# A change to a kernel

A Trainium2 kernel in Tile for eight cores. Each change is traced through the code before it is run; then its result is given, and at the end why.

## The inputs

From the reference program:

~~~python
kernel_name = 'mk_prb_d1_jaxref_r8_455eb1'
~~~

The reference program's inputs, by name, type and shape, before any split over the cores:

~~~text
L0_attn_hidden_states: bfloat16 [1, 1024, 512]
L0_attn_in_proj_w: bfloat16 [18560, 512]
L0_attn_conv_w: bfloat16 [10240, 1, 4]
L0_attn_conv_b: bfloat16 [10240]
L0_attn_dt_bias: bfloat16 [128]
L0_attn_A_log: bfloat16 [128]
L0_attn_D: bfloat16 [128]
L0_attn_norm_w: bfloat16 [8192]
L0_attn_out_proj_w: bfloat16 [512, 8192]
L0_ffn_c1_w: bfloat16 [16, 512]
L0_ffn_c2_w: bfloat16 [1792, 16]
L0_ffn_w1: bfloat16 [1792, 512]
L0_ffn_w2t: bfloat16 [1792, 512]
~~~

## The kernel

This version passes the check below.

~~~python
import concourse.bass as bass
import concourse.tile as tile
from concourse import mybir
from concourse.kernels.custom_comms.mesh import (
    tile_mesh_allgather_device,
    tile_mesh_reducescatter_device,
)
ALL8 = ("core_a", "core_b", "hbm")
BF = mybir.dt.bfloat16
F32 = mybir.dt.float32
ACT = mybir.ActivationFunctionType
ALU = mybir.AluOpType
AX = mybir.AxisListType
P = 128
HID = 512
T = 1024
NC_ = T // P
KK = HID // P
H = 16
HD = 64
DIN = 8192
GRP = 1024
INT = 224
PIECES = (2, 2, 2, 2)
LOOK = 2
GLOOK = 2
def input_shard_spec():
    return {
        "L0_attn_dt_bias": (ALL8,),
        "L0_attn_A_log": (ALL8,),
        "L0_attn_D": (ALL8,),
        "L0_attn_norm_w": (ALL8,),
        "L0_attn_out_proj_w": (None, ALL8),
        "L0_ffn_c2_w": (ALL8, None),
        "L0_ffn_w1": (ALL8, None),
        "L0_ffn_w2t": (ALL8, None),
    }
def kernel(tc, ins, outs):
    nc = tc.nc
    x_d = ins["L0_attn_hidden_states"]
    w_d = ins["L0_attn_in_proj_w"]
    cw_d = ins["L0_attn_conv_w"]
    cb_d = ins["L0_attn_conv_b"]
    out = outs[0]
    pid = nc.sync.partition_id()
    with (
        tc.sbuf_pool(name="const", bufs=1) as cst,
        tc.sbuf_pool(name="raw", bufs=1) as rawp,
        tc.sbuf_pool(name="work", bufs=2) as wk,
        tc.psum_pool(name="ps", bufs=2) as ps,
    ):
        def psA(shape, name, dt=F32):
            return ps.tile(shape, dt, name=name, tag="A", bufs=3)
        def psY(shape, name):
            return ps.tile(shape, F32, name=name, tag="Y", bufs=3)
        def psT(shape, name, dt=BF):
            return ps.tile(shape, dt, name=name, tag="T", bufs=2)
        def r2(shape, name):
            return rawp.tile(shape, BF, name=name, tag="r2", bufs=8)
        ET = mybir.EngineType
        with tc.manual_schedule(engines={ET.SP, ET.Activation}):
            nc.scalar.preload_act_table_set("natural_log_exp_and_others")
            xin = []
            def load_x(g, eng):
                t_ = wk.tile([P, 2, HID], BF, name="xin", tag="xin", bufs=4)
                eng.dma_start(out=t_[:], in_=x_d[0, g * 2 * P:(g + 1) * 2 * P, :].rearrange("(c p) k -> p c k", p=P))
                xin.append(t_)
            load_x(0, nc.scalar)
            load_x(1, nc.scalar)
            wdc = rawp.tile([32, HID], BF, name="wdc")
            wb = r2([P, 2, HID], "wb")
            wxT = cst.tile([P, KK, GRP], BF, name="wxT")
            for k in range(KK):
                nc.sync.dma_start_transpose(out=wxT[:, k, :], in_=w_d[bass.ds(pid * GRP + DIN, GRP), k * P:(k + 1) * P])
            load_x(2, nc.sync)
            load_x(3, nc.sync)
            for i in range(2):
                nc.sync.dma_start(out=wb[:, i, :], in_=w_d[bass.ds(pid * P + (2 * DIN + 1024 * i), P), :])
            nc.sync.dma_start(out=wdc[0:16, :], in_=w_d[bass.ds(pid * H + (2 * DIN + 2048), H), :])
            nc.sync.dma_start(out=wdc[16:32, :], in_=ins["L0_ffn_c1_w"][:, :])
            cwx = cst.tile([P, 8, 4], BF, name="cwx")
            cwb = cst.tile([P, 2, 4], BF, name="cwb")
            cbb = cst.tile([P, 2], BF, name="cbb")
            cbx = cst.tile([P, 8], BF, name="cbx")
            wgT = cst.tile([P, KK, GRP], BF, name="wgT")
            wbT = cst.tile([P, KK, 2, P], BF, name="wbT")
            nc.sync.dma_start(
                out=cwx[:],
                in_=cw_d[bass.ds(pid * GRP, GRP), 0, :].rearrange("(p q) k -> p q k", q=8),
            )
            nc.sync.dma_start(out=cbx[:], in_=cb_d[bass.ds(pid * GRP, GRP)].rearrange("(p q) -> p q", q=8))
            for i in range(2):
                nc.sync.dma_start(out=cwb[:, i, :], in_=cw_d[bass.ds(pid * P + (DIN + 1024 * i), P), 0, :])
                nc.sync.dma_start(out=cbb[:, i:i + 1], in_=cb_d[bass.ds(pid * P + (DIN + 1024 * i), P)].unsqueeze(1))
            for i in range(2):
                nc.sync.dma_start_transpose(out=wbT[:, :, i, :], in_=wb[:, i, :])
            c2 = rawp.tile([112, 2, 2, 16], BF, name="c2")
            for i in range(2):
                nc.sync.dma_start(out=c2[:, :, i, :], in_=ins["L0_ffn_c2_w"].rearrange("(q p) k -> p q k", q=2))
            for k in range(KK):
                nc.sync.dma_start_transpose(out=wgT[:, k, :], in_=w_d[bass.ds(pid * GRP, GRP), k * P:(k + 1) * P])
            w1T = cst.tile([P, KK, INT], BF, name="w1T")
            for k in range(KK):
                nc.sync.dma_start_transpose(out=w1T[:, k, :], in_=ins["L0_ffn_w1"][:, k * P:(k + 1) * P])
            w2 = cst.tile([112, 2, HID], BF, name="w2")
            nc.sync.dma_start(out=w2[:], in_=ins["L0_ffn_w2t"].rearrange("(q p) k -> p q k", q=2))
            wo = [r2([P, GRP], "wo") for _ in range(4)]
            for mb in range(4):
                nc.sync.dma_start(out=wo[mb][:], in_=ins["L0_attn_out_proj_w"][mb * P:(mb + 1) * P, :])
            xres = cst.tile([P, NC_, HID // 8], BF, name="xres")
            nc.sync.dma_start(out=xres[:], in_=x_d[0, :, bass.ds(pid * (HID // 8), HID // 8)].rearrange("(c p) k -> p c k", p=P))
            nw = cst.tile([P, 8], BF, name="nw")
            nc.sync.dma_start(out=nw[:], in_=ins["L0_attn_norm_w"].rearrange("(p q) -> p q", q=8))
        with tc.manual_schedule(engines={ET.Pool, ET.DVE}):
            onesf = cst.tile([P, P], F32, name="onesf")
            nc.vector.memset(onesf[:], 1.0)
            onesb = cst.tile([P, P], BF, name="onesb")
            nc.vector.memset(onesb[:], 1.0)
            def tri(name, cmp, base, pat, mult, src, dt_):
                f = cst.tile([P, P], dt_, name=name)
                nc.gpsimd.affine_select(out=f[:], in_=src[:], compare_op=cmp, fill=0.0,
                                        base=base, pattern=[[pat, P]], channel_multiplier=mult)
                return f
            ident = tri("identb", ALU.is_equal, 0, -1, 1, onesb, BF)
            alog = cst.tile([P, H], BF, name="alog")
            dtb = cst.tile([P, H], BF, name="dtb")
            dD = cst.tile([P, H], BF, name="dD")
            for t_, nm in ((dtb, "L0_attn_dt_bias"), (alog, "L0_attn_A_log"), (dD, "L0_attn_D")):
                nc.gpsimd.dma_start(out=t_[:], in_=ins[nm][:].unsqueeze(0).broadcast_to([P, H]))
            le_f = tri("lef", ALU.is_ge, 0, 1, -1, onesf, F32)
            le_b = tri("leb", ALU.is_ge, 0, 1, -1, onesb, BF)
            gt_f = tri("gtf", ALU.is_gt, 0, -1, 1, onesf, F32)
            gt_b = tri("gtb", ALU.is_gt, 0, -1, 1, onesb, BF)
            mhalf = cst.tile([P, 2], F32, name="mhalf")
            nc.gpsimd.memset(mhalf[:, 0:1], -0.5)
            nc.gpsimd.memset(mhalf[:, 1:2], 0.5)
            eps = cst.tile([P, 1], F32, name="eps")
            nc.vector.memset(eps[:], 1e-5)
            leE = cst.tile([P, P, H], BF, name="leE")
            nc.gpsimd.tensor_copy(out=leE[:], in_=le_b[:].unsqueeze(2).broadcast_to([P, P, H]))
        def cp(eng, out, in_):
            if eng is nc.scalar:
                nc.scalar.copy(out=out, in_=in_)
            else:
                eng.tensor_copy(out=out, in_=in_)
        def transpose_group(srcs, dst, width=P, eng=None, rows=P):
            n = len(srcs)
            pt = psT([P, n, width], "ptr")
            for i, s in enumerate(srcs):
                nc.tensor.transpose(pt[0:rows, i, :], s, ident[0:s.shape[0], 0:s.shape[0]])
            cp(eng or nc.vector, dst, pt[0:rows])
        xnT = cst.tile([P, KK, T], BF, name="xnT")
        mvs = cst.tile([P, 2, 4, 2], F32, name="mvs")
        rss = cst.tile([P, 2, 4], F32, name="rss")
        def ln_stats(c):
            st = wk.tile([P, 6], F32, name="st")
            nc.vector.bn_stats(out=st[:], in_=xin[c // 2][:, c % 2, :])
            nc.vector.bn_aggr(out=mvs[:, c // 4, c % 4, :], in_=st[:])
        def ln_rstd(c, n=2):
            r = rss[:, c // 4, c % 4:c % 4 + n]
            nc.scalar.activation(out=r, in_=mvs[:, c // 4, c % 4:c % 4 + n, 1], func=ACT.Ln, bias=eps[:])
            nc.scalar.activation(out=r, in_=r, func=ACT.Exp, scale=-0.5)
        def ln_apply(c):
            xn = xin[c // 2][:, c % 2, :]
            nc.vector.tensor_scalar(out=xn, in0=xn, scalar1=mvs[:, c // 4, c % 4, 0:1],
                                    scalar2=rss[:, c // 4, c % 4:c % 4 + 1], op0=ALU.subtract, op1=ALU.mult)
        def ln_trans(c, eng=nc.scalar):
            xn = xin[c // 2][:, c % 2, :]
            transpose_group([xn[:, k * P:(k + 1) * P] for k in range(KK)],
                            xnT[:, :, c * P:(c + 1) * P], eng=eng)
        wdcT = cst.tile([P, KK, 32], BF, name="wdcT")
        PAD = 3
        bpre = cst.tile([P, 2, PAD + T], BF, name="bpre")
        nc.vector.memset(bpre[:, :, 0:PAD], 0.0)
        xpre = cst.tile([P, 2, 8 * (PAD + 512)], BF, name="xpre")
        def xp(q, th, a=0, b=PAD + 512):
            return xpre[:, th, q * (PAD + 512) + a:q * (PAD + 512) + b]
        nc.vector.memset(xpre[:, 0, :].rearrange("p (q t) -> p q t", q=8)[:, :, 0:PAD], 0.0)
        cwxf = cst.tile([P, 8, 4], F32, name="cwxf")
        cwbf = cst.tile([P, 2, 4], F32, name="cwbf")
        cbxf = cst.tile([P, 8], F32, name="cbxf")
        dgb = cst.tile([P, 2, 4, P], BF, name="dgb")
        BCT = cst.tile([P, 2, T], BF, name="BCT")
        Btok = cst.tile([P, NC_, P], BF, name="Btok")
        nc.vector.memset(dgb[:, 0], 0.0)
        def warm(n):
            wt = psY([P, 512], "warm")
            for _ in range(n):
                nc.tensor.matmul(wt[:], onesb[:], dgb[:, 0].rearrange("p k f -> p (k f)"), start=True, stop=True)
        def proj1(dst, lhs, th, eng):
            pp = psA([P, 512], "pp")
            for k in range(KK):
                nc.tensor.matmul(pp[:], lhs(k), xnT[:, k, th * 512:(th + 1) * 512],
                                 start=(k == 0), stop=(k == KK - 1))
            cp(eng, dst, pp[:])
        def proj_bc(i, th, eng):
            t0 = th * 512
            proj1(bpre[:, i, PAD + t0:PAD + t0 + 512], lambda k: wbT[:, k, i, :], th, eng)
        def proj_x(q, th, eng):
            proj1(xp(q, th, PAD), lambda k: wxT[:, k, :].rearrange("p (c q) -> p q c", q=8)[:, q, :], th, eng)
        z = cst.tile([P, NC_, H], F32, name="z")
        za = cst.tile([P, NC_, H], F32, name="za")
        dt = cst.tile([P, NC_, H], F32, name="dt")
        Ab = cst.tile([P, H], F32, name="Ab")
        a = cst.tile([P, NC_, H], F32, name="a")
        abf = cst.tile([P, NC_, H], BF, name="abf")
        edec = cst.tile([P, 3, NC_, H], F32, name="edec")
        uhl = cst.tile([P, NC_, 2, 16], BF, name="uhl")
        dtx = cst.tile([P, NC_, H, 8], BF, name="dtx")
        ex = cst.tile([P, NC_, H, 8], BF, name="ex")
        wx_ = cst.tile([P, NC_, H, 8], BF, name="wx_")
        sx = cst.tile([P, NC_, H, 8], BF, name="sx")
        dDx = cst.tile([P, H, 8], BF, name="dDx")
        zps = []
        def dt_proj():
            zp = psA([P, NC_, 32], "zp")
            zps.append(zp)
            for c in range(NC_):
                for k in range(KK):
                    nc.tensor.matmul(zp[:, c, :], xnT[:, k, c * P:(c + 1) * P], wdcT[:, k, :],
                                     start=(k == 0), stop=(k == KK - 1))
        def dt_chain1():
            zp = zps[0]
            nc.vector.tensor_tensor(out=z[:], in0=zp[:, :, 0:16], in1=dtb[:].unsqueeze(1).broadcast_to([P, NC_, H]),
                                    op=ALU.add)
            nc.vector.scalar_tensor_tensor(out=za[:], in0=z[:], scalar=-1.0, in1=z[:], op0=ALU.mult, op1=ALU.min)
            nc.scalar.activation(out=Ab[:], in_=alog[:], func=ACT.Exp)
            nc.scalar.activation(out=za[:], in_=za[:], func=ACT.Exp)
            nc.scalar.activation(out=za[:], in_=za[:], func=ACT.Ln, bias=1.0)
            nc.vector.tensor_copy(out=uhl[:, :, 0, :], in_=zp[:, :, 16:32])
            nc.vector.tensor_tensor(out=uhl[:, :, 1, :], in0=zp[:, :, 16:32], in1=uhl[:, :, 0, :], op=ALU.subtract)
        def dt_chain2():
            nc.vector.scalar_tensor_tensor(out=dt[:], in0=z[:], scalar=0.0, in1=za[:], op0=ALU.max, op1=ALU.add)
            nc.vector.scalar_tensor_tensor(out=a[:], in0=dt[:], scalar=-1.0,
                                           in1=Ab[:].unsqueeze(1).broadcast_to([P, NC_, H]),
                                           op0=ALU.mult, op1=ALU.mult)
            nc.vector.tensor_copy(out=abf[:], in_=a[:])
        def decays():
            cums = psA([P, 3, NC_ * H], "cums")
            af = a[:].rearrange("p c h -> p (c h)")
            nc.tensor.matmul(cums[:, 0, :], le_f[:], af, start=True, stop=True)
            nc.tensor.matmul(cums[:, 1, :], gt_f[:], af, start=True, stop=True)
            nc.tensor.matmul(cums[:, 2, :], onesf[:], af, start=True, stop=True)
            nc.scalar.activation(out=edec[:].rearrange("p s c h -> p s (c h)"), in_=cums[:], func=ACT.Exp)
        def expand():
            nc.vector.tensor_tensor(out=edec[:, 1], in0=edec[:, 1], in1=dt[:], op=ALU.mult)
            for t_, src in ((dtx, dt[:]), (ex, edec[:, 0]), (wx_, edec[:, 1]), (sx, edec[:, 2])):
                nc.gpsimd.tensor_copy(out=t_[:], in_=src.unsqueeze(3).broadcast_to([P, NC_, H, 8]))
            nc.gpsimd.tensor_copy(out=dDx[:], in_=dD[:].unsqueeze(2).broadcast_to([P, H, 8]))
        L = cst.tile([P, NC_, H, P], BF, name="L")
        Rs = {}
        def makeR(c, eng=nc.vector):
            R = wk.tile([P, P, H], BF, name="R", tag="r4", bufs=3)
            eng.tensor_tensor(out=R[:], in0=leE[:], in1=abf[:, c, :].unsqueeze(1).broadcast_to([P, P, H]),
                                    op=ALU.mult)
            Rs[c] = R
        def makeL(c, b):
            df = psY([P, 32, H], "df")
            nc.tensor.matmul(df[:].rearrange("p i h -> p (i h)"), gt_b[:],
                             Rs[c][:, b * 32:(b + 1) * 32, :].rearrange("p i h -> p (i h)"), start=True, stop=True)
            nc.scalar.activation(out=L[:, c, :, b * 32:(b + 1) * 32].rearrange("p h i -> p i h"),
                                 in_=df[:], func=ACT.Exp)
        def conv_consts(i):
            for t_, src in (((cwxf, cwx), (cbxf, cbx)), ((cwbf, cwb),))[i]:
                nc.vector.tensor_copy(out=t_[:], in_=src[:])
        def conv_diag_bc():
            for i in range(2):
                nc.gpsimd.tensor_tensor(out=dgb[:, i], in0=ident[:].unsqueeze(1).broadcast_to([P, 4, P]),
                                        in1=cwbf[:, i, :].unsqueeze(2).broadcast_to([P, 4, P]), op=ALU.mult)
        bcs = {}
        def conv_bc_pe(th, psum):
            t0 = th * 512
            for i in range(2):
                pp = psum([P, 512], "pp")
                for k in range(4):
                    nc.tensor.matmul(pp[:], dgb[:, i, k, :], bpre[:, i, t0 + k:t0 + k + 512],
                                     start=(k == 0), stop=(k == 3))
                bcs[th, i] = pp
        def conv_bc_act(th):
            t0 = th * 512
            for i in range(2):
                nc.scalar.activation(out=BCT[:, i, t0:t0 + 512], in_=bcs[th, i][:], func=ACT.Silu, bias=cbb[:, i:i + 1])
        def b_trans(th):
            nc.sync.dma_start_transpose(out=Btok[:, th * 4:(th + 1) * 4, :], in_=BCT[:, 0, th * 512:(th + 1) * 512])
        def conv_x(q, th, eng=nc.vector):
            if th == 0:
                nc.gpsimd.tensor_copy(out=xp(q, 1, 0, PAD), in_=xp(q, 0, 512))
            ta = wk.tile([P, 2, 512], BF, name="ta", tag="xin", bufs=4)
            tb = wk.tile([P, 2, 512], BF, name="tb", tag="xin", bufs=4)
            for k in range(4):
                one = dict(scalar2=cbxf[:, q:q + 1], op1=ALU.add) if k == 0 else dict(scalar2=None)
                eng.tensor_scalar(out=(ta if k < 2 else tb)[:, k % 2, :], in0=xp(q, th, k, k + 512),
                                  scalar1=cwxf[:, q, k:k + 1], op0=ALU.mult, **one)
            eng.tensor_tensor(out=ta[:], in0=ta[:], in1=tb[:], op=ALU.add)
            nc.gpsimd.tensor_tensor(out=xp(q, th, PAD), in0=ta[:, 0, :], in1=ta[:, 1, :], op=ALU.add)
        xtall = cst.tile([P, NC_, 8, P], BF, name="xtall")
        xts = [xtall[:, c].rearrange("p q (h d) -> p q h d", h=H) for c in range(NC_)]
        xcs = [wxT[:].rearrange("p c (q d) -> p c q d", q=8),
               xpre[:, 0, 0:4 * GRP].rearrange("p (c q d) -> p c q d", c=4, q=8)]
        dgx = {}
        NQ = 4
        def silu_x(q, th, src):
            nc.scalar.activation(out=xcs[th][:, :, q, :], in_=src, func=ACT.Silu, bias=cbx[:, q:q + 1])
        def conv_silu(c, th, nq=8):
            src = xpre[:, th, :].rearrange("p (q t) -> p q t", q=8)[:, 0:nq, PAD + c * P:PAD + (c + 1) * P]
            nc.scalar.activation(out=xcs[th][:, c, 0:nq, :], in_=src, func=ACT.Silu)
        def conv_diag(q):
            if q % 2 == 0:
                dgx[q // 2] = wk.tile([P, 2, 4, P], BF, name="dgx", tag="xin", bufs=4)
            nc.gpsimd.tensor_tensor(out=dgx[q // 2][:, q % 2], in0=ident[:].unsqueeze(1).broadcast_to([P, 4, P]),
                                    in1=cwxf[:, q, :].unsqueeze(2).broadcast_to([P, 4, P]), op=ALU.mult)
        def conv_pe(q, th):
            pp = psA([P, 4, P], "pp")
            for k in range(4):
                nc.tensor.matmul(pp[:].rearrange("p c d -> p (c d)"), dgx[q // 2][:, q % 2, k, :],
                                 xp(q, th, k, k + 512), start=(k == 0), stop=(k == 3))
            silu_x(q, th, pp[:])
        def x_trans(th, cs=range(4)):
            for c in cs:
                nc.sync.dma_start_transpose(out=xtall[:, th * 4 + c], in_=xcs[th][:, c].rearrange("p q d -> p (q d)"))
        uT = cst.tile([32, NC_, P], BF, name="uT")
        c2T = cst.tile([32, 2, 112], BF, name="c2T")
        woT = cst.tile([P, 8, HID], BF, name="woT")
        nwf = cst.tile([P, 8], F32, name="nwf")
        def ffn_weights():
            transpose_group([c2[:, q].rearrange("p i k -> p (i k)") for q in range(2)], c2T[:], width=112, rows=32)
            transpose_group([uhl[:, c].rearrange("p i k -> p (i k)") for c in range(NC_)], uT[:], rows=32,
                            eng=nc.scalar)
        def out_weights(qs):
            if 0 in qs:
                nc.vector.tensor_copy(out=nwf[:], in_=nw[:])
            for q in qs:
                pt = psT([P, 4, P], "ptr")
                for mb in range(4):
                    nc.tensor.transpose(pt[:, mb, :], wo[mb][:].rearrange("p (c q) -> p q c", q=8)[:, q, :], ident[:])
                nc.vector.tensor_scalar(out=woT[:, q, :], in0=pt[:].rearrange("p a b -> p (a b)"),
                                        scalar1=nwf[:, q:q + 1], scalar2=None, op0=ALU.mult)
        def bch(t_, n=8):
            return t_.unsqueeze(1).broadcast_to([P, n, H, 8])
        Ds = {c: {} for c in range(NC_)}
        piece_of = [(p, j, n) for p, n in enumerate(PIECES) for j in range(n)]
        state = {"part": None}
        def rms(c):
            D = Ds[c]
            ms = wk.tile([P, 1], F32, name="ms")
            rr = wk.tile([P, 2], F32, name="rr")
            nc.gpsimd.tensor_scalar(out=ms[:], in0=D["ssq"][:], scalar1=1.0 / GRP, scalar2=1e-5,
                                    op0=ALU.mult, op1=ALU.add)
            nc.gpsimd.tensor_tensor(out=rr[:], in0=ms[:].broadcast_to([P, 2]), in1=mhalf[:], op=ALU.pow)
            D["rr"] = rr
        def state_decay(c):
            if 0 < c < NC_ - 1:
                Sd = wk.tile([P, 8, H, 8], BF, name="Sd", bufs=1)
                nc.gpsimd.tensor_tensor(out=Sd[:], in0=Ds[c]["S"][:], in1=bch(sx[:, c]), op=ALU.mult)
                Ds[c]["Sd"] = Sd
        def cross(c):
            if c == 0:
                return
            t1 = wk.tile([P, 8, H, 8], BF, name="t1")
            for hf in range(2):
                cs = psY([P, 4, H, 8], "cs")
                qs = slice(hf * 4, (hf + 1) * 4)
                nc.tensor.matmul(cs[:].rearrange("p q h d -> p (q h d)"), BCT[:, 1, c * P:(c + 1) * P],
                                 Ds[c]["S"][:, qs].rearrange("p q h d -> p (q h d)"),
                                 start=True, stop=True)
                nc.vector.tensor_tensor(out=t1[:, qs], in0=cs[:], in1=bch(ex[:, c], 4), op=ALU.mult)
            Ds[c]["u"] = t1
        def cross_add(c):
            if c > 0:
                t1 = Ds[c]["u"]
                nc.vector.tensor_tensor(out=t1[:], in0=t1[:], in1=Ds[c]["Dx"], op=ALU.add)
        def ffn_scale(c):
            D = Ds[c]
            hs = wk.tile([P, INT], BF, name="hs")
            nc.vector.tensor_scalar(out=hs[:], in0=D["hm"][:], scalar1=D["rr"][:, 1:2], scalar2=None, op0=ALU.mult)
            D["hs"] = hs
        def new_state(c):
            if c == NC_ - 1:
                return
            D = Ds[c]
            Snew = wk.tile([P, 8, H, 8], BF, name="Sst")
            for hf in range(2):
                dS = psY([P, 512], "dS")
                qs = slice(hf * 4, (hf + 1) * 4)
                nc.tensor.matmul(dS[:], Btok[:, c, :], D["xw"][:, qs].rearrange("p q h d -> p (q h d)"),
                                 start=True, stop=True)
                nc.scalar.copy(out=Snew[:, qs].rearrange("p q h d -> p (q h d)"), in_=dS[:])
            Ds[c + 1]["S"] = Snew
        def state_add(c):
            if 0 < c < NC_ - 1:
                Snew = Ds[c + 1]["S"]
                nc.vector.tensor_tensor(out=Snew[:], in0=Snew[:], in1=Ds[c]["Sd"][:], op=ALU.add)
        def ydiag(c, hf):
            D = Ds[c]
            if hf == 0:
                D["y"] = wk.tile([P, 8, H, 8], BF, name="y")
            y = D["y"]
            Yd = psY([P, 8, 8, 8], "Yd")
            for h in range(8):
                nc.tensor.matmul(Yd[:, h], L[:, c, hf * 8 + h, :], D["xs"][:, :, hf * 8 + h, :],
                                 start=True, stop=True)
            hs = slice(hf * 8, (hf + 1) * 8)
            nc.scalar.copy(out=y[:, :, hs, :].rearrange("p q h d -> p h q d"), in_=Yd[:])
        def ygate(c):
            D = Ds[c]
            y = D["y"]
            nc.vector.tensor_tensor(out=y[:], in0=y[:], in1=(D["u"][:] if c > 0 else D["Dx"]), op=ALU.add)
            nc.vector.tensor_tensor(out=y[:], in0=y[:], in1=D["sg"][:], op=ALU.mult)
        def ysquare(c):
            D = Ds[c]
            sq = wk.tile([P, GRP], BF, name="sq", bufs=1)
            D["ssq"] = wk.tile([P, 1], F32, name="ssq")
            nc.scalar.activation(out=sq[:], in_=D["y"][:].rearrange("p q h d -> p (q h d)"), func=ACT.Square,
                                 accum_out=D["ssq"][:])
        def ytrans(c):
            D = Ds[c]
            yf = D["y"][:].rearrange("p q h d -> p (q h d)")
            D["yT"] = wk.tile([P, 8, P], BF, name="yT")
            transpose_group([yf[:, q * P:(q + 1) * P] for q in range(8)], D["yT"][:], eng=nc.scalar)
        def htrans(c):
            D = Ds[c]
            D["hT"] = wk.tile([112, 2, P], BF, name="hT")
            transpose_group([D["hs"][:, q * 112:(q + 1) * 112] for q in range(2)], D["hT"][:], rows=112, eng=nc.scalar)
        def outproj(c, steps=range(10)):
            D = Ds[c]
            for q in steps:
                if q == 0:
                    D["p1"] = psA([P, HID], "p1")
                if q < 8:
                    nc.tensor.matmul(D["p1"][:], D["yT"][:, q, :], woT[:, q, :], start=(q == 0),
                                     stop=(q == 7 and c >= NC_ - 2))
                else:
                    nc.tensor.matmul(D["p1"][:], D["hT"][:, q - 8, :], w2[:, q - 8, :], start=False, stop=(q == 9))
        def ffn_trans(c, eng):
            D = Ds[c]
            D["hT"] = wk.tile([112, 2, P], BF, name="hT")
            transpose_group([D["hm"][:, q * 112:(q + 1) * 112] for q in range(2)], D["hT"][:], rows=112, eng=eng)
        def ffn_out(c, evac=True):
            D = Ds[c]
            p2 = psA([P, HID], "p2")
            for q in range(2):
                nc.tensor.matmul(p2[:], D["hT"][:, q, :], w2[:, q, :], start=(q == 0), stop=(q == 1))
            D["p2"] = p2
            if evac:
                ffn_evac(c)
        def ffn_evac(c):
            D = Ds[c]
            D["F"] = wk.tile([P, HID], F32, name="F", tag="xin", bufs=4)
            nc.scalar.copy(out=D["F"][:], in_=D["p2"][:])
        def part_sum(c):
            D = Ds.pop(c)
            pc, j, n = piece_of[c]
            if j == 0:
                state["part"] = wk.tile([P, n, HID], BF, name="part")
            part = state["part"]
            nc.vector.scalar_tensor_tensor(out=part[:, j, :], in0=D["p1"][:], scalar=D["rr"][:, 0:1], in1=D["F"][:],
                                           op0=ALU.mult, op1=ALU.add)
            return (c - j, n, part) if j == n - 1 else None
        def ytrans2(c):
            D = Ds[c]
            yf = D["y"][:].rearrange("p q h d -> p (q h d)")
            D["yT"] = wk.tile([P, 8, P], BF, name="yT")
            for i, e in ((0, nc.scalar), (1, nc.vector)):
                transpose_group([yf[:, q * P:(q + 1) * P] for q in range(4 * i, 4 * i + 4)],
                                D["yT"][:, 4 * i:4 * i + 4, :], eng=e)
        def part_out(c):
            D = Ds.pop(c)
            p1 = D["p1"]
            pc, j, n = piece_of[c]
            if j == 0:
                state["part"] = wk.tile([P, n, HID], BF, name="part")
            part = state["part"]
            nc.scalar.activation(out=part[:, j, :], in_=p1[:], func=ACT.Copy, scale=D["rr"][:, 0:1])
            return (c - j, n, part) if j == n - 1 else None
        def xscale(c):
            D = Ds[c]
            xt = xts[c]
            D["xs"] = r2([P, 8, H, 8], "xs")
            nc.vector.tensor_tensor(out=D["xs"][:], in0=xt, in1=bch(dtx[:, c]), op=ALU.mult)
            if c < NC_ - 1:
                D["xw"] = r2([P, 8, H, 8], "xw")
                (nc.vector if c == 0 else nc.gpsimd).tensor_tensor(out=D["xw"][:], in0=xt, in1=bch(wx_[:, c]),
                                                                   op=ALU.mult)
        def dscale(c):
            Ds[c]["Dx"] = xts[c]
            nc.gpsimd.tensor_tensor(out=xts[c], in0=xts[c], in1=bch(dDx[:]), op=ALU.mult)
        def gmat_pe(c):
            tsl = slice(c * P, (c + 1) * P)
            gm = psT([P, P], "gm", F32)
            nc.tensor.matmul(gm[:], BCT[:, 0, tsl], BCT[:, 1, tsl], start=True, stop=True)
            Ds[c]["gm"] = gm
        def gmat_dve(c):
            Gm = wk.tile([P, P], BF, name="Gm")
            nc.vector.tensor_tensor(out=Gm[:], in0=Ds[c]["gm"][:], in1=le_b[:], op=ALU.mult)
            nc.vector.tensor_tensor(out=L[:, c], in0=L[:, c],
                                    in1=Gm[:].unsqueeze(1).broadcast_to([P, H, P]), op=ALU.mult)
        def gmat(c):
            gmat_pe(c)
            gmat_dve(c)
        def gate(c, hf):
            D = Ds[c]
            if hf == 0:
                D["sg"] = r2([P, 8, H, 8], "sg")
            gp = psA([P, 8, 8, 8], "gp")
            for k in range(KK):
                nc.tensor.matmul(gp[:].rearrange("p h d q -> p (h d q)"), xnT[:, k, c * P:(c + 1) * P],
                                 wgT[:, k, hf * 512:(hf + 1) * 512], start=(k == 0), stop=(k == KK - 1))
            nc.scalar.activation(out=D["sg"][:, :, hf * 8:(hf + 1) * 8, :].rearrange("p q h d -> p h d q"),
                                 in_=gp[:], func=ACT.Silu)
        def ffn(c):
            ffn_pe(c)
            ffn_dve(c)
        def ffn_pe(c):
            fp = psA([P, 2, INT], "fp")
            for k in range(KK):
                nc.tensor.matmul(fp[:, 0, :], xnT[:, k, c * P:(c + 1) * P], w1T[:, k, :],
                                 start=(k == 0), stop=(k == KK - 1))
            nc.tensor.matmul(fp[:, 1, :], uT[:, c, :], c2T[:].rearrange("p q c -> p (q c)"),
                             start=True, stop=True)
            Ds[c]["fp"] = fp
        def ffn_dve(c):
            fp = Ds[c]["fp"]
            mx = wk.tile([P, 7], F32, name="mx")
            iv = fp[:, 1, :].rearrange("p (b s) -> p b s", s=32)
            nc.vector.tensor_reduce(out=mx[:], in_=iv, axis=AX.X, op=ALU.max)
            mk = wk.tile([P, 7, 32], BF, name="mk")
            nc.vector.tensor_tensor(out=mk[:], in0=iv, in1=mx[:].unsqueeze(2).broadcast_to([P, 7, 32]), op=ALU.is_ge)
            hm = wk.tile([P, INT], BF, name="hm", bufs=3)
            nc.vector.scalar_tensor_tensor(out=hm[:], in0=fp[:, 0, :], scalar=0.0,
                                           in1=mk[:].rearrange("p b s -> p (b s)"), op0=ALU.max, op1=ALU.mult)
            Ds[c]["hm"] = hm
        GROUPS = [list(range(8))]
        def reduce_piece(c0, n, part):
            mine = wk.tile([P, n, HID // 8], BF, name="mine")
            every = wk.tile([P, n, 8, HID // 8], BF, name="every")
            block = tc.collective(replica_groups=GROUPS, shared_outs=[mine[:], every[:]], shared_ins=[part[:]], sems=1)
            cc = block.__enter__()
            inc = cc.remote_dma_broadcast_einops(
                mine[:], part[:], remote_sem=cc.sems[0], reduce="R p c (S f) -> S p c f", op=ALU.add, sizes={"S": 8})
            return c0, n, part, mine, every, block, cc, inc
        def gather_piece(c0, n, part, mine, every, block, cc, inc):
            nc.gpsimd.tensor_tensor(out=mine[:], in0=mine[:], in1=xres[:, c0:c0 + n], op=ALU.add)
            inc += cc.remote_dma_broadcast_einops(
                every[:], mine[:], remote_sem=cc.sems[0], repeat="R p c f -> S p c R f", sizes={"S": 8})
            cc.wait_inc(cc.sems[0], inc, acquire=[every[:]], acquire_for_writing=[part[:]])
            block.__exit__(None, None, None)
            return c0, n, every[:]
        def store_piece(c0, n, every):
            nc.sync.dma_start(
                out=out[0, c0 * P:(c0 + n) * P, :].rearrange("(c p) m -> p c m", p=P),
                in_=every.rearrange("p c r f -> p c (r f)"))
        TAIL = ((NC_ - 4, 2), (NC_ - 2, 1), (NC_ - 1, 1))
        F8 = HID // 8
        def open_last():
            E = {}
            every = [wk.tile([P, 2, 8, F8], BF, name="every") for _ in range(2)]
            E["every"] = [every[0][:], every[1][:, 0:1], every[1][:, 1:2]]
            box = [wk.tile([P, 2, 9, F8], BF, name="box", tag="r4", bufs=3) for _ in range(2)]
            E["box"] = [box[0][:], box[1][:, 0:1], box[1][:, 1:2]]
            mine = [wk.tile([P, 2, F8], BF, name="mine") for _ in range(2)]
            E["sum"] = [mine[0][:], mine[1][:, 0:1], mine[1][:, 1:2]]
            for j, (c0, n) in enumerate(TAIL):
                nc.gpsimd.tensor_copy(out=E["box"][j][:, :, 8, :], in_=xres[:, c0:c0 + n])
            E["block"] = tc.collective(replica_groups=GROUPS, sems=2 * len(TAIL),
                                       shared_outs=[e[:] for e in every] + [b[:, :, 0:8, :] for b in box])
            E["cc"] = E["block"].__enter__()
            return E
        def send_last(E, j, part):
            cc = E["cc"]
            dst = E["box"][j][:, :, 0:8, :]
            inc = cc.remote_dma_broadcast_einops(dst, part, remote_sem=cc.sems[2 * j],
                                                 rearrange="R p c (S f) -> S p c R f", sizes={"S": 8})
            cc.wait_inc(cc.sems[2 * j], inc, acquire=[dst])
        def sum_last(E, j):
            with nc.allow_low_precision(reason="the slice is rounded once, to the output's type"):
                nc.vector.tensor_reduce(out=E["sum"][j], in_=E["box"][j].rearrange("p c r f -> p c f r"),
                                        axis=AX.X, op=ALU.add)
        def spread_last(E, j):
            cc = E["cc"]
            inc = cc.remote_dma_broadcast_einops(E["every"][j], E["sum"][j], remote_sem=cc.sems[2 * j + 1],
                                                 repeat="R p c f -> S p c R f", sizes={"S": 8})
            cc.wait_inc(cc.sems[2 * j + 1], inc, acquire=[E["every"][j]])
        def close_last(E):
            E["block"].__exit__(None, None, None)
        V, A = nc.vector, nc.scalar
        man = tc.manual_schedule(engines={ET.Pool, ET.PE, ET.Activation, ET.DVE})
        with man:
            warm(14)
            for c in range(2):
                ln_stats(c)
            ln_rstd(0)
            for c in range(2, 4):
                ln_stats(c)
            ln_rstd(2)
            ln_apply(0)
            ln_trans(0)
            warm(2)
            ln_apply(1)
            ln_trans(1)
            warm(2)
            ln_apply(2)
            ln_apply(3)
            ln_trans(2, V)
            warm(2)
            ln_trans(3, V)
            warm(1)
            proj_x(0, 0, A)
            for c in range(4, 8):
                ln_stats(c)
            conv_consts(0)
            proj_x(1, 0, A)
            ln_rstd(4, 4)
            proj_x(2, 0, A)
            conv_x(0, 0)
            proj_x(3, 0, A)
            for c in range(4, 8):
                ln_apply(c)
            transpose_group([wdc[:, k * P:(k + 1) * P] for k in range(KK)], wdcT[:], width=32, eng=A)
            proj_bc(0, 0, A)
            ln_trans(4)
            ln_trans(5)
            proj_bc(1, 0, A)
            ln_trans(6)
            ln_trans(7)
            conv_x(1, 0)
            conv_x(2, 0)
            proj_x(4, 0, A)
            dt_proj()
            dt_chain1()
            proj_x(5, 0, A)
            dt_chain2()
            makeR(0)
            conv_consts(1)
            proj_x(6, 0, A)
            proj_x(7, 0, A)
            makeR(1)
            decays()
            expand()
            makeR(2)
            rest = [lambda i=i: proj_bc(i, 1, A) for i in range(2)]
            rest += [lambda q=q: proj_x(q, 1, V if q in (1, 3, 5) else A) for q in range(8)]
            for c in range(NC_):
                for b in range(4):
                    makeL(c, b)
                    if b % 2 and rest and c * 4 + b > 4:
                        rest.pop(0)()
                if c + 3 < NC_:
                    makeR(c + 3, nc.gpsimd if c in (0, 3) else V)
                conv_x((c + 3) % 8, (c + 3) // 8)
                if c == 2:
                    conv_diag_bc()
                if c == 4:
                    ffn_weights()
            assert not rest
            conv_bc_pe(0, psY)
            conv_silu(0, 0)
            x_trans(0, [0])
            conv_x(3, 1)
            for q in range(NQ, 8):
                conv_diag(q)
            conv_bc_act(0)
            b_trans(0)
            gate(0, 0)
            ffn_pe(0)
            out_weights([0, 1])
            conv_silu(1, 0)
            x_trans(0, [1])
            ffn_dve(0)
            gmat(0)
            gate(0, 1)
            xscale(0)
            dscale(0)
            gate(1, 0)
            conv_silu(2, 0)
            x_trans(0, [2])
            ffn_pe(1)
            gmat(1)
            gate(1, 1)
            xscale(1)
            conv_silu(3, 0)
            x_trans(0, [3])
            ffn_dve(1)
            red = gat = sto = None
            for c in range(NC_ - 2):
                o = c > 0
                state_decay(c)
                new_state(c)
                if o:
                    ysquare(c - 1)
                    rms(c - 1)
                cross(c)
                cross_add(c)
                if c > 1:
                    red = part_out(c - 2)
                if red:
                    gat = reduce_piece(*red)
                    red = None
                ydiag(c, 0)
                if c == 0:
                    conv_pe(4, 1)
                    conv_silu(0, 1, NQ)
                    out_weights([2, 3, 4])
                    conv_pe(5, 1)
                gate(c + GLOOK, 0)
                ydiag(c, 1)
                if c == 0:
                    conv_pe(6, 1)
                    conv_silu(1, 1, NQ)
                    out_weights([5, 6, 7])
                    conv_pe(7, 1)
                ygate(c)
                if o:
                    ffn_scale(c - 1)
                state_add(c)
                dscale(c + 1)
                if o:
                    ytrans(c - 1)
                ffn_pe(c + LOOK)
                if o:
                    htrans(c - 1)
                gate(c + GLOOK, 1)
                gmat_pe(c + LOOK)
                if c < NC_ - 3:
                    ffn_dve(c + LOOK)
                    gmat_dve(c + LOOK)
                    xscale(c + LOOK)
                if c == 0:
                    conv_silu(2, 1, NQ)
                    conv_silu(3, 1, NQ)
                    x_trans(1)
                    conv_bc_pe(1, psA)
                    conv_bc_act(1)
                    b_trans(1)
                if sto:
                    store_piece(*sto)
                    sto = None
                if gat:
                    sto = gather_piece(*gat)
                    gat = None
                if 0 < c < NC_ - 3:
                    outproj(c - 1)
            c = NC_ - 2
            ysquare(c - 1)
            state_decay(c)
            cross(c)
            ytrans(c - 1)
            rms(c - 1)
            new_state(c)
            outproj(c - 2, range(4))
            ffn_trans(c, A)
            gmat_dve(c + 1)
            xscale(c + 1)
            dscale(c + 1)
            if sto:
                store_piece(*sto)
                sto = None
            ends = open_last()
            outproj(c - 2, range(4, 10))
            state_add(c)
            ffn_scale(c - 1)
            htrans(c - 1)
            ydiag(c, 0)
            ydiag(c, 1)
            cross_add(c)
            ffn_dve(c + 1)
            cross(c + 1)
            ydiag(c + 1, 0)
            ffn_out(c, False)
            ffn_trans(c + 1, A)
            red = part_out(c - 2)
            assert red is None
            ygate(c)
            outproj(c - 1, range(4))
            ydiag(c + 1, 1)
            ffn_evac(c)
            outproj(c - 1, range(4, 10))
            cross_add(c + 1)
            _, _, part = part_out(c - 1)
            send_last(ends, 0, part[:])
            ygate(c + 1)
            ytrans2(c)
            ffn_out(c + 1, False)
            ysquare(c)
            rms(c)
            outproj(c, range(4))
            ffn_evac(c + 1)
            ytrans2(c + 1)
            outproj(c, range(4, 8))
            ysquare(c + 1)
            part_sum(c)
            part = state["part"]
            send_last(ends, 1, part[:, 0:1])
            rms(c + 1)
            sum_last(ends, 0)
            spread_last(ends, 0)
            outproj(c + 1, range(8))
            store_piece(*TAIL[0], ends["every"][0])
            part_sum(c + 1)
            send_last(ends, 2, part[:, 1:2])
            sum_last(ends, 1)
            spread_last(ends, 1)
            store_piece(*TAIL[1], ends["every"][1])
            sum_last(ends, 2)
            spread_last(ends, 2)
            close_last(ends)
            store_piece(*TAIL[2], ends["every"][2])
~~~

## The check

Each version is built for the chip and then run in the instruction-level simulator with its race detector on. The run must end, and the outputs must be finite and agree with the reference within bounds. A version can fail by a data race, a semaphore race, a deadlock, NaN or inf, wrong values, a read of memory that it has not written, or a refusal by the build. The simulator fills memory that was never written with NaN and refuses most reads of bytes that still belong to an earlier tile. Tile gives a tile its slot at its first write; tiles of one tag take their slots in the order in which the code first writes them, while other ready work may be reordered; a deadlock over slots is found when the kernel is built.

## Change 1, to the kernel above

~~~diff
--- before.py
+++ after.py
@@ -364,6 +364,8 @@
                                  Ds[c]["S"][:, qs].rearrange("p q h d -> p (q h d)"),
                                  start=True, stop=True)
                 nc.vector.tensor_tensor(out=t1[:, qs], in0=cs[:], in1=bch(ex[:, c], 4), op=ALU.mult)
+                if hf == 0 and c < NC_ - 2:
+                    ytrans_pe(c - 1)
             Ds[c]["u"] = t1
         def cross_add(c):
             if c > 0:
@@ -412,11 +414,20 @@
             D["ssq"] = wk.tile([P, 1], F32, name="ssq")
             nc.scalar.activation(out=sq[:], in_=D["y"][:].rearrange("p q h d -> p (q h d)"), func=ACT.Square,
                                  accum_out=D["ssq"][:])
+        def ytrans_pe(c):
+            D = Ds[c]
+            yf = D["y"][:].rearrange("p q h d -> p (q h d)")
+            pt = psT([P, 8, P], "ptr")
+            for q in range(8):
+                nc.tensor.transpose(pt[:, q, :], yf[:, q * P:(q + 1) * P], ident[:])
+            D["yTp"] = pt
+        def ytrans_act(c):
+            D = Ds[c]
+            D["yT"] = wk.tile([P, 8, P], BF, name="yT")
+            nc.scalar.copy(out=D["yT"][:], in_=D["yTp"][:])
         def ytrans(c):
-            D = Ds[c]
-            yf = D["y"][:].rearrange("p q h d -> p (q h d)")
-            D["yT"] = wk.tile([P, 8, P], BF, name="yT")
-            transpose_group([yf[:, q * P:(q + 1) * P] for q in range(8)], D["yT"][:], eng=nc.scalar)
+            ytrans_pe(c)
+            ytrans_act(c)
         def htrans(c):
             D = Ds[c]
             D["hT"] = wk.tile([112, 2, P], BF, name="hT")
@@ -642,7 +653,7 @@
             for c in range(NC_):
                 for b in range(4):
                     makeL(c, b)
-                    if b % 2 and rest and c * 4 + b > 4:
+                    if c > 0 and rest and (b == 1 or b == 3 and c % 2 == 0):
                         rest.pop(0)()
                 if c + 3 < NC_:
                     makeR(c + 3, nc.gpsimd if c in (0, 3) else V)
@@ -665,9 +676,9 @@
             out_weights([0, 1])
             conv_silu(1, 0)
             x_trans(0, [1])
+            gate(0, 1)
             ffn_dve(0)
             gmat(0)
-            gate(0, 1)
             xscale(0)
             dscale(0)
             gate(1, 0)
@@ -699,26 +710,30 @@
                 if c == 0:
                     conv_pe(4, 1)
                     conv_silu(0, 1, NQ)
-                    out_weights([2, 3, 4])
+                    out_weights([2])
                     conv_pe(5, 1)
+                    out_weights([3])
                 gate(c + GLOOK, 0)
                 ydiag(c, 1)
                 if c == 0:
                     conv_pe(6, 1)
                     conv_silu(1, 1, NQ)
-                    out_weights([5, 6, 7])
+                    out_weights([4])
                     conv_pe(7, 1)
-                ygate(c)
+                    out_weights([5])
+                if c == 1:
+                    out_weights([6, 7])
                 if o:
                     ffn_scale(c - 1)
+                ygate(c)
                 state_add(c)
                 dscale(c + 1)
                 if o:
-                    ytrans(c - 1)
+                    ytrans_act(c - 1)
                 ffn_pe(c + LOOK)
+                gate(c + GLOOK, 1)
                 if o:
                     htrans(c - 1)
-                gate(c + GLOOK, 1)
                 gmat_pe(c + LOOK)
                 if c < NC_ - 3:
                     ffn_dve(c + LOOK)
~~~

### Trace

1. The hunks in diff order.
- `cross` calls `ytrans_pe(c - 1)` after its first half when `c < NC_ - 2`; this touches PSUM tag T.
- `ytrans` is split into `ytrans_pe` (eight transposes) and `ytrans_act` (the copy into `yT`).
- The pop condition for `rest` changes in the `makeL` loop.
- `gate(0, 1)` moves before `ffn_dve(0)`.
- `out_weights` is spread: q=2,3,4,5 in trip 0, q=6,7 in trip 1. It touches T, `woT` and `wo` (tag r2, bufs=8).
- `ffn_scale` moves before `ygate`.
- `ytrans_act` replaces `ytrans`.
- `gate(c + GLOOK, 1)` moves before `htrans`.

2. Does `rest` empty before `assert not rest`? It holds 2 + 8 = 10 entries. c=1,3,5,7 pop one each and c=2,4,6 pop two each, 4 + 6 = 10. The order is bc0 at c=1; bc1 and x0 at c=2; x1 at c=3; x2 and x3 at c=4; x4 at c=5; x5 and x6 at c=6; x7 at c=7. The first `conv_x(0, 1)` runs at the end of c=5, `conv_x(1, 1)` at c=6, `conv_x(2, 1)` at c=7 and `conv_x(3, 1)` later. Each has its projection before it, so both the count and the order hold.

3. Is each transposed chunk ready? `cross(0)` returns early. For c=1..5, `ytrans_pe(c - 1)` reads `Ds[c-1]["y"]`, finished by `ygate(c - 1)` one trip earlier. `part_out(c - 2)` pops only chunk c-2. At c=6, `c < NC_ - 2` is false and the tail calls `ytrans(c - 1)` itself. `yTp` is written for 0..4 and copied for 0..4. The tile is 8*128*2 = 2048 bytes, one bank, and ScalarE may read PSUM. This closes.

4. Does tag T (2 slots) stall in trip 1? `yTp` of chunk 0 holds one slot while q=6 and q=7 need tiles. If q=7 had to wait for the `yTp` slot, `ytrans_act(0)` would free it. The ACT work ahead of that copy is the `new_state(1)` copies, `ysquare(0)`, the two `ydiag(1, ·)` copies and the gate(3,0) Silu. The PE work those need all precedes the q=7 transposes. No cycle comes from T alone.

5. Does `woT` arrive before use? `outproj(0)` runs at the end of trip 1, after `out_weights([6, 7])`. `nwf` is written in the call containing q=0. The values are in place, if execution gets there.

6. The delay also extends the life of `wo`. Every q reads all four through `wo[mb][:].rearrange(...)[:, q, :]`, so all four live until the q=7 transposes. The r2 tiles in first-write order are: wb (1), wo (2-5), sg0 (6), xs0 (7), xw0 (8), sg1 (9), xs1 (10), xw1 (11), sg2 (12). There are eight slots.

7. Running the tag: sg1 takes the slot of wb, dead after its `wbT` transposes. Live then are four wo, sg0, xs0, xw0 and sg1, which is eight. xs1 needs one: xw0 is last read by the `new_state(0)` matmuls, which PE reaches after `gate(1, 1)` without DVE work behind `xscale(1)`. xw1 on Pool needs another: xs0 is freed by the `ydiag(0, 1)` matmuls. On PE those follow `conv_pe(4, 1)`, q=2, `conv_pe(5, 1)`, q=3 and the gate(2,0) matmuls, all of which can proceed since DVE is past xs1. So both get slots.

8. Who frees a slot for sg2? Live are four wo, sg0, sg1, xs1 and xw1: eight again. sg2's first write is the Silu of `gate(2, 0)` on ACT in trip 0. The candidates are:
- sg0: last read by `ygate(0)`, which needs `y` from the `ydiag(0, 1)` copy. That is `nc.scalar.copy(out=y[:, :, hs, :]...)`, placed after the gate(2,0) Silu in the manual order of ACT. It is behind the blocked instruction.
- sg1, xs1 and xw1: last read by `ygate(1)`, `ydiag(1, 1)` and `new_state(1)`, all in trip 1.
- wo: last read by the q=7 transposes, now under `if c == 1:`, on PE after the trip-1 matmuls.

9. Can PE reach trip 1 while ACT is held? Tag A has three slots. gp of gate(2,0) is held because its reader is the blocked Silu. `conv_pe(6, 1)` takes a second and `conv_pe(7, 1)` a third; their `silu_x` readers are also behind on ACT. `ffn_pe(2)` then asks for a fourth `psA` tile and PE stops in trip 0. Even without that limit, trip 1's `cross(1)` calls `ytrans_pe(0)`, which needs `ygate(0)` and so the blocked ACT copy. PE therefore cannot reach q=6 or q=7.

10. Does the same tag resolve before the change? There q=5,6,7 follow `conv_pe(6, 1)` in trip 0. At that point only gp and one pp hold tag A, the transposes use T tiles, and their reader is DVE `tensor_scalar` ahead of `ygate(0)`. So all four wo slots are freed while ACT waits on sg2. The ordering that resolved the count of eight is exactly what this diff moves. The suspicion is followed to a cycle: sg2 write → wo release → q=7 transposes → `ygate(0)` → `ydiag(0, 1)` copy → sg2 write.

11. Remaining places. `gate(0, 1)` earlier writes only the second half of sg0, so tag order is unchanged; its gp takes a tag A slot beside fp(0), which `ffn_dve(0)` frees. `ffn_scale(c - 1)` reads `rr` from `rms`, earlier in the trip, and does not depend on `ygate(c)`. `gate(c + GLOOK, 1)` before `htrans` changes only PE and ACT order and adds no tile.

12. Weighing: the indices, the values and tag T all close. The r2 cycle rests on fixed engine order in the manual block and on first-write order within the tag, so it does not depend on timing. The forecast is a deadlock over slots, found when the kernel is built, before any output exists.

Verdict before the run: it deadlocks (chance of passing: 4 in 100).

### Result

The version deadlocked.

~~~text
concourse.bass_interp.DeadlockException: Deadlock detected!
Tile sg_916 (needed by I-922, InstActivation from kernel.py::519) is waiting for a slot of tag 'r2' of pool 'raw' (bufs=8); all of that tag's slots are held by sg_785, sg_835, wo_158, wo_159, wo_160, wo_161, xs_861, xw_863.
Tile fp_961 (needed by I-962, InstMatmult from kernel.py::527) is waiting for a slot of tag 'A' of pool 'ps' (bufs=3); all of that tag's slots are held by gp_917, pp_933, pp_946.
If the tiles on a line above must be live at the same time, raise bufs= for their tag or give some of them another tag.
Core 0, ins I-932, InstTensorCopy from kernel.py::405 deadlocked waiting for instruction I-922, InstActivation from kernel.py::519 to start in instruction I-932
Core 0, ins I-938, InstActivation from kernel.py::303 deadlocked waiting for instruction I-932, InstTensorCopy from kernel.py::405 to start in instruction I-938
Core 0, ins I-939, InstActivation from kernel.py::306 deadlocked waiting for instruction I-938, InstActivation from kernel.py::303 to start in instruction I-939
Core 0, ins I-951, InstActivation from kernel.py::303 deadlocked waiting for instruction I-939, InstActivation from kernel.py::306 to start in instruction I-951
Core 0, ins I-958, InstTensorTensor from kernel.py::409 deadlocked waiting for instruction I-932, InstTensorCopy from kernel.py::405 to complete in instruction I-958
Core 0, ins I-959, InstTensorTensor from kernel.py::410 deadlocked waiting for instruction I-932, InstTensorCopy from kernel.py::405 to complete in instruction I-959
Core 0, ins I-959, InstTensorTensor from kernel.py::410 deadlocked waiting for instruction I-958, InstTensorTensor from kernel.py::409 to complete in instruction I-959
Core 0, ins I-963, InstMatmult from kernel.py::527 deadlocked waiting for instruction I-962, InstMatmult from kernel.py::527 to start in instruction I-963
[cut]
~~~

## Trying a fix

Steps 8 to 10 found this cycle. `sg_916` (I-922) waits on `r2` while `wo_158` to `wo_161` stay held for trip 1's `out_weights([6, 7])`; PE stops at `fp_961`. All q must run in trip 0, ahead of `ffn_pe(2)` on PE and `ygate(0)` on DVE.

~~~diff
--- before.py
+++ after.py
@@ -722,5 +722,5 @@
                     conv_pe(7, 1)
                     out_weights([5])
-                if c == 1:
+                if c == 0:
                     out_weights([6, 7])
                 if o:
~~~

While ACT waits for sg2, PE can run `conv_pe(6, 1)` and `conv_pe(7, 1)` in the two remaining A slots. The q=4 to q=7 transposes then alternate over the two T slots, which DVE frees ahead of `ygate(0)`, so the wo slots open before `ffn_pe(2)`. The remaining risk is a second fault in later trips, where `yTp`, the hs transposes and gm share T; their readers follow in the same order, so it looks small. Chance of passing: 90 in 100.

The patched version passed the check.

The pass confirms that the cycle is gone; the patched version was not run on a chip. The patch cures the fault and gives up only the move of q=6 and q=7 to trip 1. "All q must run in trip 0" is false: `out_weights([0, 1])` runs before it. Only the last `wo` reads, the q=7 transposes, have to come ahead of `ffn_pe(2)` on TensorE. The demand that q=6 and q=7 come ahead of `ygate(0)` on DVE is too strict: q=4 and q=5 free both T slots, so the q=6 and q=7 transposes could run even if their DVE readers stood behind `ygate(0)`.

## Why change 1 failed

The deciding rule comes from the message: a first write waits for a release within its tag, here behind the fixed engine order of `manual_schedule`. The tag A limit is a needed part of the cycle. `new_state(1)` comes before `cross(1)` on TensorE and is the last reader of xw1, so reaching it would free a slot for sg2.

Before the change, `out_weights([5, 6, 7])` after `conv_pe(6, 1)` protected these lines.

On a chip. The build stops while the instructions are being ordered, so no program exists and nothing reaches a chip.

The trace in hindsight. The forecast is right, but one argument in step 9 is false. It says that even without the tag A limit `ytrans_pe(0)` in `cross(1)` would keep TensorE from q=6 and q=7. The matmuls of `new_state(1)` come earlier; once they had run, the Silu could write sg2, and `ygate(0)` would follow. The cycle that step 10 writes through `wo` alone leaves out this release, which only the tag A limit blocks. Step 8 decided it: its eight holders are the eight that the message names. The first part of step 9 is also confirmed. The failing run does not test steps 3, 4 and 5 beyond trip 0. The patched version keeps the split `ytrans` and passed, which bears out step 3; with q=6 and q=7 back in trip 0, it does not test the trip-1 placement that steps 4 and 5 weigh.

To carry over. When a change delays the last read of tiles in a shared tag, list the tag's live tiles at each later first write, and check that a release is reachable without waiting for work behind the blocked instruction on its own engine, and without needing a slot of another tag whose holders are all read only by that instruction or behind it.
